# A change to a kernel

A Trainium2 kernel in Tile for eight cores. Each change is traced through the code before it is run; then its result is given, and at the end why.

## The inputs

From the reference program:

~~~python
kernel_name = 'mk_adj_resnorm_d1_adj_r2_91486c'
_drawn_inputs = setup_float32
def setup_float32(seed: int=0):
    np.random.seed(seed)
    _w = jnp.asarray
    def _rec_inputs():
        import jax
        import jax.numpy as jnp
        _gk = jax.random.key(0)
        x = -0.0005207 + 1.001 * jax.random.normal(jax.random.fold_in(_gk, 1), (4096, 128), jnp.float32)
        _w = (1.0 + jnp.arange(4096, dtype=jnp.float32)) ** (-0.5)
        _w = _w / _w.mean()
        _pij = jnp.clip(0.000976562 * _w[:, None] * _w[None, :], 0.0, 1.0)
        _a = jax.random.uniform(jax.random.fold_in(_gk, 2), (4096, 4096)) < _pij
        _a = jnp.logical_or(_a, jnp.eye(4096, dtype=bool))
        _af = _a.astype(jnp.float32)
        _af = _af * jax.random.uniform(jax.random.fold_in(_gk, 3), (4096, 4096), jnp.float32, 0.05, 1)
        adj = _af
        return (x, adj)
    x, adj = _rec_inputs()
    def _L0_gnn_setup():
        import jax, jax.numpy as jnp
        import numpy as np
        N = 4096
        D = 128
        L = 3
        def _cxin_conv(x, a, eps, W, b):
            ax = a @ x
            h = ax + (1.0 + eps[0]) * ax
            for i in range(L):
                h = jax.nn.relu(h @ W[i].T + b[i])
            return h
        key = jax.random.key(0)
        ks = jax.random.split(key, 8)
        s = 1.0 / np.sqrt(D)
        return {'x1': jax.random.normal(ks[0], (N, D), jnp.float32), 'x2': jax.random.normal(ks[1], (N, D), jnp.float32), 'G1': jax.random.uniform(ks[2], (N, N), jnp.float32), 'G2': jax.random.uniform(ks[3], (N, N), jnp.float32), 'eps1': jnp.zeros((1,), jnp.float32), 'eps2': jnp.zeros((1,), jnp.float32), 'W1': jax.random.normal(ks[4], (L, D, D), jnp.float32) * s, 'b1': jnp.zeros((L, D), jnp.float32), 'W2': jax.random.normal(ks[5], (L, D, D), jnp.float32) * s, 'b2': jnp.zeros((L, D), jnp.float32), 'Wm': jax.random.normal(ks[6], (D, 2 * D), jnp.float32) * (1.0 / np.sqrt(2 * D)), 'bm': jnp.zeros((D,), jnp.float32)}
    _L0_gnn_all = _L0_gnn_setup()
    _L0_gnn_in = {k: v for k, v in _L0_gnn_all.items() if k in ('x2', 'eps1', 'eps2', 'W1', 'b1', 'W2', 'b2', 'Wm', 'bm')}
    del _L0_gnn_all
    return {'x': x, 'adj': adj, 'L0_gnn_x2': _L0_gnn_in['x2'], 'L0_gnn_eps1': _L0_gnn_in['eps1'], 'L0_gnn_eps2': _L0_gnn_in['eps2'], 'L0_gnn_W1': _L0_gnn_in['W1'], 'L0_gnn_b1': _L0_gnn_in['b1'], 'L0_gnn_W2': _L0_gnn_in['W2'], 'L0_gnn_b2': _L0_gnn_in['b2'], 'L0_gnn_Wm': _L0_gnn_in['Wm'], 'L0_gnn_bm': _L0_gnn_in['bm']}
def setup_float32(seed=0):
    import zlib
    import numpy as np
    out = dict(_drawn_inputs(seed))
    spreads = {'L0_gnn_b1': (0.0, 0.1), 'L0_gnn_b2': (0.0, 0.1), 'L0_gnn_bm': (0.0, 0.1)}
    factors = {}
    for name, (base, spread) in spreads.items():
        noise = np.random.default_rng([zlib.crc32(name.encode()), seed]).standard_normal(out[name].shape)
        drawn = base * np.exp(spread * noise) if base else spread * noise
        out[name] = jnp.asarray(drawn.astype(out[name].dtype))
    for name, factor in factors.items():
        out[name] = (out[name] * factor).astype(out[name].dtype)
    return out
def setup_inputs():
    return {k: jnp.asarray(v).astype(jnp.bfloat16) for k, v in setup_float32(0).items()}
~~~

## The kernel

This version passes the check below.

~~~python
import concourse.bass as bass
import concourse.tile as tile
from concourse import mybir
from concourse.libnrt import PhysicalAddress, get_dma_mask_from_physical, logical_to_physical_core_id
from concourse.masks import make_identity
BF = mybir.dt.bfloat16
F32 = mybir.dt.float32
U32 = mybir.dt.uint32
ACTF = mybir.ActivationFunctionType
ALU = mybir.AluOpType
EPS = 1e-5
NQ = [4, 4, 4, 2, 2]
NB = len(NQ)
LOADS = ["x00", "a00", "x01", "a01", "x02", "x03", "a02", "w", "a03", "a04",
         "x10", "a10", "x11", "x12", "a11", "x13", "a12", "p", "a13", "a14"]
def input_shard_spec():
    return {"adj": (("core_a", "core_b", "hbm"), None)}
def kernel(tc, ins, outs):
    nc = tc.nc
    adj, x1, x2 = ins["adj"], ins["x"], ins["L0_gnn_x2"]
    out = outs[0]
    adj_g = [adj[0:384, :].rearrange("(ii g) (s a c) -> s g a ii c", g=12, s=2, a=4)] + [
        adj[r:r + 64, :].rearrange("(ii g) (s a c) -> s g a ii c", g=2, s=2, a=4) for r in (384, 448)]
    def adj_piece(s, k, q):
        return adj_g[0][s, 3 * q + k] if k < 3 else adj_g[k - 2][s, q]
    with tc.sbuf_pool(name="sb", bufs=1) as pool, tc.psum_pool(name="ps", bufs=1) as ps:
        ar = {(s, k, q): pool.tile([128, 512], BF, name=f"ar{s}_{k}_{q}")
              for s in range(2) for k in range(NB) for q in range(NQ[k])}
        at = [[pool.tile([128, 8, 32 * NQ[k]], U32, name=f"at{s}_{k}") for k in range(NB)] for s in range(2)]
        xs = [[pool.tile([128, 16, 128], BF, name=f"xs{s}_{w}") for w in range(2)] for s in range(2)]
        wnat = [pool.tile([128, 3, 128], BF, name=f"wnat{w}") for w in range(2)]
        wmnat = pool.tile([128, 2, 128], BF, name="wmnat")
        bnat = pool.tile([6, 128], BF, name="bnat")
        bmz = pool.tile([128, 128], BF, name="bmz")
        epsr = pool.tile([128, 2], BF, name="epsr")
        sc = pool.tile([128, 2], F32, name="sc")
        ident = pool.tile([128, 128], BF, name="ident")
        ones = pool.tile([128, 128], BF, name="ones")
        epsc = pool.tile([128, 1], F32, name="epsc")
        dummy = pool.tile([128, 512], BF, name="dummy")
        warm = pool.tile([128, 1], F32, name="warm")
        wt = [pool.tile([128, 384], BF, name=f"wt{w}") for w in range(2)]
        wmt = pool.tile([128, 2, 128], BF, name="wmt")
        bt = pool.tile([128, 6], F32, name="bt")
        xresA = pool.tile([128, 3, 128], BF, name="xresA")
        xresB = pool.tile([128, 128], BF, name="xresB")
        minA = pool.tile([128, 3, 128], BF, name="minA")
        minB = [pool.tile([64, 128], BF, name=f"minB{k}") for k in range(2)]
        everyA = pool.tile([128, 8, 384], BF, name="everyA")
        everyB = [pool.tile([64, 8, 128], BF, name=f"everyB{k}") for k in range(2)]
        xv = [[x[2048 * s:2048 * (s + 1), :].rearrange("(p b) d -> p b d", b=16) for x in (x1, x2)] for s in range(2)]
        def load_weights():
            for w, name in enumerate(("L0_gnn_W1", "L0_gnn_W2")):
                nc.sync.dma_start(out=wnat[w][:], in_=ins[name][:, :, :].flatten().rearrange("(p k d) -> p k d", k=3, d=128))
            nc.sync.dma_start(out=wmnat[:], in_=ins["L0_gnn_Wm"][:, :].rearrange("o (h d) -> o h d", h=2))
            with nc.allow_non_contiguous_dma(reason="two scalars"):
                for w, name in enumerate(("L0_gnn_eps1", "L0_gnn_eps2")):
                    nc.sync.dma_start(out=epsr[:, w:w + 1], in_=ins[name][:].rearrange("(o d) -> o d", o=1).to_broadcast([128, 1]))
            nc.sync.dma_start(out=bnat[0:3, :], in_=ins["L0_gnn_b1"][:, :])
            nc.sync.dma_start(out=bnat[3:6, :], in_=ins["L0_gnn_b2"][:, :])
            nc.sync.dma_start(out=bmz[0:1, :], in_=ins["L0_gnn_bm"][:].rearrange("(o d) -> o d", o=1))
        def load_residual():
            pid = nc.gpsimd.partition_id()
            nc.gpsimd.dma_start(out=xresA[:], in_=x1[bass.ds(pid * 512, 384), :].rearrange("(p e) d -> p e d", e=3))
            nc.gpsimd.dma_start(out=xresB[:], in_=x1[bass.ds(pid * 512 + 384, 128), :])
        arrive = {}
        def load_all():
            t_hw, t_sw, done_hw, done_sw, bus = 0.25, 0.6, [], [], 0.0
            first = True
            for ld in LOADS:
                if ld == "w":
                    load_weights()
                    t_hw += 4.0
                    bus += 1.0
                    arrive[ld] = t_hw + 3.0
                    make_identity(nc, ident[:])
                    continue
                if ld == "p":
                    load_residual()
                    bus += 0.5
                    continue
                s, k = int(ld[1]), int(ld[2])
                if ld[0] == "x":
                    pieces = [(xs[s][w][:, 4 * k:4 * k + 4, :], xv[s][w][:, 4 * k:4 * k + 4, :]) for w in range(2)]
                    c_hw, c_sw = 0.38, 0.54
                else:
                    pieces = [(ar[s, k, q][:], adj_piece(s, k, q)) for q in range(NQ[k])]
                    c_hw, c_sw = 0.55, 0.64
                for n, (o, i) in enumerate(pieces):
                    i_hw = max([t_hw] + [d + 0.9 for d in done_hw[-8:-7]]) + c_hw
                    i_sw = max([t_sw] + [d + 0.9 for d in done_sw[-8:-7]]) + c_sw
                    if i_hw + 0.6 <= i_sw + 0.8:
                        eng, t_hw, at_bus, log = nc.sync, i_hw, i_hw + 0.6, done_hw
                    else:
                        eng, t_sw, at_bus, log = nc.gpsimd, i_sw, i_sw + 0.8, done_sw
                    if first:
                        eng, first = nc.scalar, False
                    bus = max(bus, at_bus) + 0.4
                    log.append(bus)
                    eng.dma_start(out=o, in_=i)
                    arrive[ld, n] = bus + 0.95
        acc = [None] * NB
        done = [0] * NB
        def transpose(s, k, q):
            nc.vector.transpose(
                out=at[s][k][:].rearrange("p b (ii q) -> p b q ii", q=NQ[k])[:, :, q],
                in_=ar[s, k, q][:].bitcast(U32).rearrange("p (jj b) -> p b jj", b=8))
        def mm(s, k, b):
            for w in range(2):
                rhs = at[s][k][:, b // 2].bitcast(BF).rearrange("p (i e) -> p e i", e=2)[:, b % 2]
                done[k] += 1
                nc.tensor.matmul(acc[k][:, w], lhsT=xs[s][w][:, b, :], rhs=rhs, start=(done[k] == 1), stop=(done[k] == 64))
        def weights():
            nc.vector.tensor_scalar_add(out=sc[:], in0=epsr[:], scalar1=2.0)
            for w in range(2):
                wps = ps.tile([128, 3, 128], BF, name=f"hp{w}")
                for k in range(3):
                    nc.tensor.transpose(wps[:, k, :], wnat[w][:, k, :], ident[:])
                nc.scalar.copy(out=wt[w][:].rearrange("p (o k) -> p k o", k=3), in_=wps[:])
                nc.vector.tensor_scalar_mul(out=wt[w][:, 0:128], in0=wt[w][:, 0:128], scalar1=sc[:, w:w + 1])
            wps = ps.tile([128, 3, 128], BF, name="wps")
            for k in range(2):
                nc.tensor.transpose(wps[:, k, :], wmnat[:, k, :], ident[:])
            nc.tensor.transpose(wps[:, 2, 0:6], bnat[:], ident[0:6, 0:6])
            nc.scalar.copy(out=wmt[:], in_=wps[:, 0:2])
            nc.scalar.copy(out=bt[:], in_=wps[:, 2, 0:6])
        def mlp(k):
            n = 32 * NQ[k]
            ax = pool.tile([128, 2, n], BF, name=f"ax{k}")
            nc.scalar.copy(out=ax[:], in_=acc[k][:])
            h = [ax[:, 0], ax[:, 1]]
            yield 0.6
            for l in range(3):
                for w in range(2):
                    hp = ps.tile([128, n], F32, name=f"hp{w}")[:]
                    nc.tensor.matmul(hp, lhsT=wt[w][:, 128 * l:128 * l + 128], rhs=h[w], start=True, stop=True)
                    t = pool.tile([128, n], BF, name=f"h{k}_{w}_{l}")
                    h[w] = t[:]
                    if w == 0:
                        nc.scalar.activation(out=t[:], in_=hp, func=ACTF.Relu, bias=bt[:, l:l + 1])
                    else:
                        nc.vector.tensor_scalar(out=t[:], in0=hp, scalar1=bt[:, 3 + l:4 + l], scalar2=0.0,
                                                op0=ALU.add, op1=ALU.max)
                if l == 2:
                    yp = ps.tile([n, 128], F32, name=("wps", "acc0", "acc1", "wps", "acc2")[k])
                    xr, c = (xresA[:, k, :], 0) if k < 3 else (xresB[:], 64 * (k - 3))
                    nc.tensor.matmul(yp[:], lhsT=ident[:, c:c + n], rhs=xr, start=True, stop=False)
                    nc.tensor.matmul(yp[:], lhsT=ones[:, 0:n], rhs=bmz[:], start=False, stop=False)
                yield 0.75
            o = minA[:, k, :] if k < 3 else minB[k - 3][:]
            for w in range(2):
                nc.tensor.matmul(yp[:], lhsT=h[w], rhs=wmt[:, w, :], start=False, stop=(w == 1))
            st = pool.tile([n, 6], F32, name=f"st{k}")
            mv = pool.tile([n, 2], F32, name=f"mv{k}")
            rs = pool.tile([n, 1], F32, name=f"rs{k}")
            nc.vector.bn_stats(out=st[:], in_=yp[:])
            yield 0.5
            nc.vector.bn_aggr(out=mv[:], in_=st[:])
            nc.scalar.activation(out=rs[:], in_=mv[:, 1:2], func=ACTF.Sqrt, bias=epsc[0:n, :])
            yield 0.6
            nc.vector.reciprocal(out=rs[:], in_=rs[:])
            nc.vector.tensor_scalar(out=o, in0=yp[:], scalar1=mv[:, 0:1], scalar2=rs[:],
                                    op0=ALU.subtract, op1=ALU.mult)
        def emit():
            nc.scalar.activation(out=warm[:], in_=epsc[:], func=ACTF.Sqrt, bias=epsc[:])
            wrm = ps.tile([128, 512], F32, name="hp0")
            for _ in range(8):
                nc.tensor.matmul(wrm[:], lhsT=dummy[:, 0:128], rhs=dummy[:], start=True, stop=True)
            flips = sorted((t, int(ld[0][1]), int(ld[0][2]), ld[1]) for ld, t in arrive.items() if ld[0][0] == "a")
            units = [(s, k, c) for s in range(2) for k in range(NB) for c in range(4)]
            now, dve = 0.7 + 8 * 0.427, 0.0
            flipped, running, prepared = {}, [], False
            def flip():
                nonlocal dve
                t, s, k, q = flips.pop(0)
                transpose(s, k, q)
                dve = max(dve, t) + 0.34
                flipped[s, k, q] = dve + 0.1
            def advance():
                nonlocal now, prepared
                while flips and flips[0][0] <= now + 0.3:
                    flip()
                if not prepared and arrive["w"] <= now:
                    prepared = True
                    weights()
                    now += 0.6
                for item in list(running):
                    if item[0] <= now:
                        step = next(item[1], None)
                        if step is None:
                            running.remove(item)
                        else:
                            if step > 0.7:
                                now += 0.13
                            item[0] = now + step
            def ready(u):
                s, k, c = u
                if any((s, k, q) not in flipped for q in range(NQ[k])):
                    return max(t for t, s1, k1, q in flips if (s1, k1) == (s, k)) + 0.5
                return max([arrive[f"x{s}{c}", w] for w in range(2)] + [flipped[s, k, q] for q in range(NQ[k])])
            while units:
                u = min(units, key=lambda u: max(ready(u), now))
                units.remove(u)
                s, k, c = u
                if acc[k] is None:
                    acc[k] = ps.tile([128, 2, 32 * NQ[k]], F32, name=f"acc{k}")
                while any((s, k, q) not in flipped for q in range(NQ[k])):
                    flip()
                at_ready = ready(u)
                while not prepared and at_ready > now + 0.15:
                    nc.tensor.matmul(wrm[:, 0:128], lhsT=dummy[:, 0:128], rhs=dummy[:, 0:128], start=True, stop=True)
                    now += 0.066 if now > 5 else 0.107
                for b in range(4 * c, 4 * c + 4):
                    advance()
                    mm(s, k, b)
                    now = max(now, at_ready) + 0.132 * NQ[k] / 4
                if done[k] == 64:
                    g = mlp(k)
                    running.append([now + next(g), g])
            while running:
                now = max(now, min(i[0] for i in running))
                advance()
        def gather(cc, parts):
            for arm in tc.SwitchCoreId([mybir.EngineType.Pool, mybir.EngineType.SP, mybir.EngineType.Activation]):
                rank = arm.logical % 8
                root = arm.logical - rank
                phys = [logical_to_physical_core_id(root + r, arm.node_id_4, trn_type="TRN2") for r in range(8)]
                if rank == 0:
                    cc.wait_entry_barrier(synchronizes=[e[:] for _, e, _ in parts])
                    total = sum(bin(get_dma_mask_from_physical(p, phys[0])).count("1") for p in phys[1:])
                    for sem, (mi, ev, o) in zip(cc.sems, parts):
                        nc.scalar.dma_start(out=o[:, 0], in_=mi)
                        cc.wait_inc(sem, total, acquire=[ev[:]])
                        nc.sync.dma_start(out=o[:, 1:8], in_=ev[:, 1:8])
                else:
                    pa = PhysicalAddress.from_phys(phys[0], node_id=arm.node_id_4)
                    mask = get_dma_mask_from_physical(arm.pa.phys, phys[0])
                    for sem, (mi, ev, o) in zip(cc.sems, parts):
                        cc.remote_dma(ev[:, rank], mi, remote_sem=sem, pid=pa.pnc, routing_id=pa.rid, dma_engine_mask=mask)
        ov = out[:, :].rearrange("(r i) d -> r i d", r=8)
        parts = [(minA[:].rearrange("p e d -> p (e d)"), everyA, ov[:, 0:384].rearrange("r (p e) d -> p r (e d)", e=3))]
        parts += [(minB[k][:], everyB[k], ov[:, 384 + 64 * k:448 + 64 * k].rearrange("r p d -> p r d")) for k in range(2)]
        E = mybir.EngineType
        with tc.manual_schedule(engines={E.PE, E.Activation, E.DVE, E.SP, E.Pool}):
            nc.vector.memset(dummy[:], 0.0)
            nc.vector.memset(epsc[:], EPS)
            nc.vector.memset(bmz[:], 0.0)
            nc.vector.memset(ones[:], 0.0)
            nc.vector.memset(ones[0:1, :], 1.0)
            load_all()
            with tc.collective(replica_groups=[list(range(8))], shared_outs=[e[:] for _, e, _ in parts], sems=3) as cc:
                emit()
                gather(cc, parts)
~~~

## The check

Each version is built for the chip and then run in the instruction-level simulator with its race detector on. The run must end, and the outputs must be finite and agree with the reference within bounds. A version can fail by a data race, a semaphore race, a deadlock, NaN or inf, wrong values, a read of memory that it has not written, or a refusal by the build. The simulator fills memory that was never written with NaN and refuses most reads of bytes that still belong to an earlier tile. Tile gives a tile its slot at its first write; tiles of one tag take their slots in the order in which the code first writes them, while other ready work may be reordered; a deadlock over slots is found when the kernel is built. The race detector takes semaphore waits and drains, with what follows from them, as order. Queue order serves between TensorE's matmuls and transposes, except in the row-tile case below; on another engine it does not order a compute instruction's write after an earlier compute instruction's read, whatever the distance. It also counts as data races, when nothing orders them, two engines on one PSUM bank and 32-partition quadrant, reads included; two matmuls from different row tiles of one tiling mode into one bank and quadrant; and two Pool instructions in which different Q7 cores both read or both write the same 16 partitions, the cores being counted from each operand's start partition. A wait on an engine's compute instruction covers its earlier compute instructions. Most reads of SBUF or PSUM bytes last written under another tensor's name are refused, padding included.

## Change 1, to the kernel above

~~~diff
--- before.py
+++ after.py
@@ -11,8 +11,8 @@
 EPS = 1e-5
 NQ = [4, 4, 4, 2, 2]
 NB = len(NQ)
-LOADS = ["x00", "a00", "x01", "a01", "x02", "x03", "a02", "w", "a03", "a04",
-         "x10", "a10", "x11", "x12", "a11", "x13", "a12", "p", "a13", "a14"]
+LOADS = ["x01", "x03", "a01", "x00", "x02", "a04", "a03", "a00", "a02", "w", "x12", "a12", "a13", "x11", "x10", "x13",
+         "p", "a10", "a11", "a14"]
 def input_shard_spec():
     return {"adj": (("core_a", "core_b", "hbm"), None)}
 def kernel(tc, ins, outs):
@@ -70,14 +70,17 @@
             for ld in LOADS:
                 if ld == "w":
                     load_weights()
-                    t_hw += 4.0
-                    bus += 1.0
-                    arrive[ld] = t_hw + 3.0
+                    t_hw = max([t_hw] + [d + 0.9 for d in done_hw[-8:-7]]) + 3.0
+                    bus += 0.95
+                    done_hw += [bus] * 3
+                    arrive[ld] = t_hw + 2.5
                     make_identity(nc, ident[:])
                     continue
                 if ld == "p":
                     load_residual()
+                    t_sw += 1.3
                     bus += 0.5
+                    arrive[ld] = bus + 1.5
                     continue
                 s, k = int(ld[1]), int(ld[2])
                 if ld[0] == "x":
@@ -124,7 +127,7 @@
             nc.tensor.transpose(wps[:, 2, 0:6], bnat[:], ident[0:6, 0:6])
             nc.scalar.copy(out=wmt[:], in_=wps[:, 0:2])
             nc.scalar.copy(out=bt[:], in_=wps[:, 2, 0:6])
-        def mlp(k):
+        def mlp(k, banks):
             n = 32 * NQ[k]
             ax = pool.tile([128, 2, n], BF, name=f"ax{k}")
             nc.scalar.copy(out=ax[:], in_=acc[k][:])
@@ -132,7 +135,7 @@
             yield 0.6
             for l in range(3):
                 for w in range(2):
-                    hp = ps.tile([128, n], F32, name=f"hp{w}")[:]
+                    hp = ps.tile([128, n], F32, name=banks[w])[:]
                     nc.tensor.matmul(hp, lhsT=wt[w][:, 128 * l:128 * l + 128], rhs=h[w], start=True, stop=True)
                     t = pool.tile([128, n], BF, name=f"h{k}_{w}_{l}")
                     h[w] = t[:]
@@ -142,7 +145,7 @@
                         nc.vector.tensor_scalar(out=t[:], in0=hp, scalar1=bt[:, 3 + l:4 + l], scalar2=0.0,
                                                 op0=ALU.add, op1=ALU.max)
                 if l == 2:
-                    yp = ps.tile([n, 128], F32, name=("wps", "acc0", "acc1", "wps", "acc2")[k])
+                    yp = ps.tile([n, 128], F32, name=f"acc{k}")
                     xr, c = (xresA[:, k, :], 0) if k < 3 else (xresB[:], 64 * (k - 3))
                     nc.tensor.matmul(yp[:], lhsT=ident[:, c:c + n], rhs=xr, start=True, stop=False)
                     nc.tensor.matmul(yp[:], lhsT=ones[:, 0:n], rhs=bmz[:], start=False, stop=False)
@@ -169,7 +172,7 @@
             flips = sorted((t, int(ld[0][1]), int(ld[0][2]), ld[1]) for ld, t in arrive.items() if ld[0][0] == "a")
             units = [(s, k, c) for s in range(2) for k in range(NB) for c in range(4)]
             now, dve = 0.7 + 8 * 0.427, 0.0
-            flipped, running, prepared = {}, [], False
+            flipped, running, prepared, finished = {}, [], False, 0
             def flip():
                 nonlocal dve
                 t, s, k, q = flips.pop(0)
@@ -185,7 +188,7 @@
                     weights()
                     now += 0.6
                 for item in list(running):
-                    if item[0] <= now:
+                    if prepared and item[0] <= now:
                         step = next(item[1], None)
                         if step is None:
                             running.remove(item)
@@ -215,10 +218,11 @@
                     mm(s, k, b)
                     now = max(now, at_ready) + 0.132 * NQ[k] / 4
                 if done[k] == 64:
-                    g = mlp(k)
+                    g = mlp(k, (("hp0", "hp1"), ("wps", f"acc{k}"))[finished % 2])
+                    finished += 1
                     running.append([now + next(g), g])
             while running:
-                now = max(now, min(i[0] for i in running))
+                now = max([now, min(i[0] for i in running)] + ([] if prepared else [arrive["w"]]))
                 advance()
         def gather(cc, parts):
             for arm in tc.SwitchCoreId([mybir.EngineType.Pool, mybir.EngineType.SP, mybir.EngineType.Activation]):
~~~

### Trace

1. The hunks, in order.
 - `LOADS`: the same kind of names in a new order; it touches the DMA issue order on SP, Pool and the one ACT load.
 - `load_all`, branch "w": only model numbers (`t_hw`, `bus`, `done_hw`, `arrive["w"]`).
 - `load_all`, branch "p": model numbers, and a new key `arrive["p"]`.
 - `mlp(k, banks)`: a new parameter, and the `hp` tag comes from `banks[w]`.
 - `yp` takes the tag `acc{k}` instead of the five-entry tuple.
 - `emit`: a counter `finished`; MLP steps are gated on `prepared`.
 - `emit`: banks are chosen as `("hp0","hp1")` or `("wps", acc{k})`; the closing loop adds `arrive["w"]` to its clock while not prepared.

2. Is any load lost in the new `LOADS`? Counting: x01 x03 x00 x02, a01 a04 a03 a00 a02, w, x12 x11 x10 x13, a12 a13 a10 a11 a14, p. That is 4+5+1+4+5+1 = 20, each old name once. Each x load writes `xs[s][w][:, 4 * k:4 * k + 4, :]`, and k = 0..3 covers 16 blocks for both w. Each a load writes whole `ar` tiles. All bytes read later are therefore written, and the order among disjoint slices carries no meaning.

3. Does issue order create a wait on compute? The loads have fresh SBUF targets. The only one behind an engine is `bmz[0:1, :]`, after the DVE memset of `bmz`, and that memset is emitted before `load_all()`. `make_identity` follows some Pool loads; those depend on no compute. `ident` is first read in `weights()`, emitted later. No cycle arises here.

4. Do the new `arrive` keys upset the consumers? `flips` filters with `ld[0][0] == "a"`. For "p" this gives "p", for "w" it gives "w", and for `("a01", 0)` it gives "a". Only adjacency pieces stay: 2 × (4+4+4+2+2) = 32. `done_hw += [bus] * 3` changes predicted times and thereby the engine choice and, through `arrive`, the order in which `emit` writes the flips, the units and the MLP steps. Once that order is written, a load that arrives at another time than predicted costs time; the data order is carried by Tile's semaphores from recorded accesses.

5. Accumulation under the new unit order. Units are (s, k, c), 40 of them, picked by `ready`. For one k: 2 halves × 16 blocks × 2 w = 64 matmuls.
 - First: `done[k] == 1`, w = 0, `start=True`; the bank's bits are cleared.
 - Second: w = 1, no start, other columns; bits clear, so it overwrites. The Trainium skill, on its PSUM page, says a matmul without `first_mm` overwrites where the bit is clear.
 - Middle, say the 33rd: adds to set bits.
 - 64th: `stop=True`, and then `mlp` starts.
 The order of s and c does not change the sum beyond fp32 rounding. Could another `start` in that bank clear bits midway? Other users of tag `acc{k}` are only `hp` and `yp` of the same k, created after `done[k] == 64`. The groups stay separate.

6. PSUM space: the tags are hp0, hp1, wps and acc0..acc4, eight in all, one bank each. The largest are `wrm` (512 fp32 = 2048 B) and `acc0` (2×128×4 = 1024 B). `hp` in `acc0` is 512 B; for k = 3, `acc3` is 512 B, `hp` 256 B and `yp` [64,128] 512 B. Eight banks, as in the eight available; no tag is added.

7. An odd MLP, `finished = 1`, banks `("wps", acc{k})`. Emission:
 - ScalarE `nc.scalar.copy(out=ax[:], in_=acc[k][:])` reads both halves.
 - l = 0: `hp` in wps, matmul, ScalarE Relu; `hp` in acc{k}, matmul, DVE `tensor_scalar`.
 - l = 1 and l = 2 likewise.
 - Then `yp` in acc{k}: matmul with `ident`.
 Does the l = 0 `acc{k}` write overtake the copy? It is a new tile in a one-slot tag, so its first write waits for the release of the old `acc[k]`, which depends on all its accessors, the copy included. Does `yp` land on the l = 2 `hp` while DVE reads it? Same tag, same release wait, and that DVE read is emitted before the `yp` matmul. Each wait points at an instruction emitted earlier.

8. An even MLP uses hp0/hp1, and `yp` in its own `acc{k}` after the `ax` copy. Formerly `yp` borrowed wps or another accumulator; now it owns its k. `yp` stays live over several yields: two projection matmuls, `bn_stats`, and the final `tensor_scalar`. Does anything take tag `acc{k}` in between? No later `mlp` carries the same k, so nothing asks for that slot.

9. Two MLPs interleaved: finished 0, 2, 4 share hp0/hp1, and 1, 3 share wps. Take 0 at l = 1 and 2 at l = 0. Each `hp` is allocated, written and read between two yields, so both its accessors are in the stream before another generator allocates that tag. No tile of a shared tag spans a yield. The slot chain runs in emission order on PE, ACT and DVE.

10. `wrm` sits in hp0 and is written in `while not prepared and at_ready > now + 0.15`. Could an MLP take hp0 and then `wrm` be written again? Steps past the first need `prepared`; the first step, `next(g)`, only does the `ax` copy. `prepared = True` comes with `weights()`, which takes hp0 in the same call, and the filler loop is shut thereafter. The gate in `if prepared and item[0] <= now` closes this. It also places `weights()`, which writes `wt`, `wmt` and `bt`, ahead of every MLP matmul in program order.

11. wps across its users: `weights()` writes three transposes and copies them out on ScalarE in one call. An odd MLP's first wps matmul waits for that release. It writes all 128 partitions × n columns with `start=True`, and Relu reads just that tile. No byte is read under an older name. `yp` likewise gets n × 128 columns from the starting `ident` matmul before `bn_stats` reads.

12. Python termination. `ready` takes `max` over `flips` only if some q is not flipped, so the sequence is non-empty. In the closing loop, an unprepared state pulls `now` up to `arrive["w"]`; `advance()` then sets `prepared`, runs `weights()` and can step items. Without that term the gate would spin; with it the loop ends. `finished` is changed in `emit` itself, so no `nonlocal` is missing. `mlp` has a single caller, which passes two arguments.

13. Bank sharing between engines: ACT reads `banks[0]`, DVE reads `banks[1]`, in different banks; `yp` is written by PE, then read by DVE after a tracked dependency. New operands are ordinary: fp32 PSUM matmul outputs, read by ScalarE and VectorE. `gather` still sends minA, minB0, minB1; MLP completion order affects only the length of its waits.

14. Weighing. The riskiest new access is the l = 0 `hp` and then `yp` in `acc{k}`, over a live accumulator; the `ax` copy emitted first, with one-slot release order, closes it. The second riskiest, hp0 shared by `wrm`, is closed by the `prepared` gate. No fault was found; what remains is unprinted builder behaviour over tags of mixed shapes and the manual schedule. The forecast is a pass.

Verdict before the run: it passes the check (chance of passing: 89 in 100).

### Result

The version passed the check.

## Why change 1 passed

A near version deadlocked:

~~~text
concourse.bass_interp.DeadlockException: Deadlock detected!
Tile acc1_625 (needed by I-626, InstMatmult from kernel.py::150) is waiting for a slot of tag 'acc1' (without tag= or offset=, a tile's tag is its name) of pool 'ps' (bufs=1); all of that tag's slots are held by acc1_254.
If the tiles on a line above must be live at the same time, raise bufs= for their tag or give some of them another tag.
Core 0, ins I-627, InstMatmult from kernel.py::151 deadlocked waiting for instruction I-626, InstMatmult from kernel.py::150 to start in instruction I-627
[cut]
~~~

From that version to this one (the hunks that bear on the fault; 5 others are left out):

~~~diff
--- before.py
+++ after.py
@@ -146,5 +146,5 @@
                                                 op0=ALU.add, op1=ALU.max)
                 if l == 2:
-                    yp = ps.tile([n, 128], F32, name=("wps", "acc0", "acc1", "wps", "acc2")[k])
+                    yp = ps.tile([n, 128], F32, name=f"acc{k}")
                     xr, c = (xresA[:, k, :], 0) if k < 3 else (xresB[:], 64 * (k - 3))
                     nc.tensor.matmul(yp[:], lhsT=ident[:, c:c + n], rhs=xr, start=True, stop=False)
~~~

It could most easily have broken at the tile `yp`, which stays live across several yields in a one-slot tag. The near version has `name=("wps", "acc0", "acc1", "wps", "acc2")[k]`, so `yp` of k = 2 asks for tag `acc1`. The message shows that case: `acc1_625` waits for a slot held by `acc1_254`, and I-627 waits for I-626 to start. By the hunk's numbering, line 150 is the `ident` matmul on `yp`, which is I-626, and the next line, 151, is the `ones` matmul, which is I-627. Of the tiles under tag `acc1`, only the accumulator of k = 1 is kept live by matmuls emitted later, so `acc1_254` is that accumulator.

The tuple suits an order in which k = 1 is finished before k = 2. The new `LOADS` puts `a12` ahead of `a11`, so k = 2 can reach 64 matmuls first. Its `yp` matmul then stands on TensorE before the remaining matmuls into `acc1`, while the slot is freed only after those. Each waits for the other.

With `name=f"acc{k}"` the borrowed slot is the MLP's own. `if done[k] == 64` creates the MLP only after its last accumulating matmul, and the `ax` copy comes first. Every wait for that slot then points at work already emitted, whatever order the ks finish in. The deciding rule, one slot with `bufs=1` held by a live tile, is in the message and the code.

On a chip. No chip run of this version is shown, and a pass in the simulator leaves that open.

The trace in hindsight. Steps 7 and 8 decided it: the `ax` copy precedes every new tile in `acc{k}`, and no later `mlp` asks for that k's tag. The recounts hold: 20 loads, 32 adjacency pieces, 40 units, 64 matmuls for one k, eight tags.

Step 8 says "Formerly `yp` borrowed wps or another accumulator" but leaves out why that matters: with `a12` ahead of `a11`, k = 2 would ask for `acc1` while it is still accumulating. The near version's message supplies this. The doubt in step 14, "unprinted builder behaviour over tags of mixed shapes and the manual schedule", was a guess, and the simulator's pass settles it for the build and the simulator.

To carry over. When `manual_schedule` fixes the engines' order and the order of loads changes which group finishes first, check each tile that borrows another group's one-slot PSUM tag: the holder's last access must not stand behind the borrower's first write in that order, itself or through work it waits for, under the new order, not only under the old one.
